# A change to a kernel

A Trainium2 kernel in raw Bass. Each change is traced through the code before it is run; then its result is given, and at the end why.

## The inputs

The reference program's inputs, by name, type and shape:

~~~text
L0_attn_Z_in: float32 [4, 256, 256]
L0_attn_A_l: float32 [32, 32]
L0_attn_r_l: float32 [1]
L0_attn_B_l: float32 [32, 32]
L0_attn_C_l: float32 [32, 32]
L0_ffn_rn_pre1: float32 [256]
L0_ffn_rn_pre2: float32 [256]
L0_ffn_rn_post1: float32 [256]
L0_ffn_rn_post2: float32 [256]
L0_ffn_rn_post: float32 [256]
L0_ffn_w_gate: float32 [256, 1024]
L0_ffn_w_up: float32 [256, 1024]
L0_ffn_w_down: float32 [1024, 256]
L0_ffn_router_w: float32 [256, 8]
L0_ffn_router_scale: float32 [256]
L0_ffn_per_expert_scale: float32 [8]
L0_ffn_we_gate: float32 [8, 256, 128]
L0_ffn_we_up: float32 [8, 256, 128]
L0_ffn_we_down: float32 [8, 128, 256]
L1_attn_w_dkv: float32 [128, 256]
L1_attn_w_q: float32 [256, 256]
L1_attn_w_uk: float32 [256, 128]
L1_attn_w_uv: float32 [256, 128]
L1_attn_w_o: float32 [256, 256]
L1_ffn_wg: float32 [256, 8]
L1_ffn_w1: float32 [8, 128, 256]
L1_ffn_w2: float32 [8, 256, 128]
~~~

## The kernel

This version passes the check below. Parts that the changes do not touch are left out, as marked.

~~~python
from collections import namedtuple
from contextlib import ExitStack
import concourse.bass as bass
from concourse import mybir
F32 = mybir.dt.float32
F32R = mybir.dt.float32r
U32 = mybir.dt.uint32
ALU = mybir.AluOpType
ACT = mybir.ActivationFunctionType
AX = mybir.AxisListType
P = 128
D = 256
TOKENS = 1024
TILES = TOKENS // P
BT = 4
BLK = BT * P
KC = D // P
E = 8
J0 = 8
U0 = J0 + E
U1 = E
LN_EPS = 1e-5
RMS_EPS = 1e-6
ROOT = float(D) ** -0.5
SA = 32
HEADS = 16
HD = D // HEADS
SLOT = 32
SEQ = 256
LAG = 2
STAGES = ["ffn0", "attn0", "ffn0", "ffn1", "attn1", "ffn1"]
WA = 2 * D + 2 * P + D + D + 2 * D
W_Q, W_C, W_K, W_V, W_O = 0, 2 * D, 3 * D, 4 * D, 5 * D
ROWS = 3 * HD
STEP = 64
Stage = namedtuple("Stage", "s kind p k before after d0 d1")
FAR = 3.0e38
NA = 3
N_SETUP = 6
def program(nc, x_in, w0, w1, wr, pre, posts, att0, r0, ident_in, cap_in, iota_in, wa, sel_in, bias_in, out,
            stages=STAGES):
    with ExitStack() as ctx:
        def sb(name, shape, dt=F32):
            return ctx.enter_context(nc.sbuf_tensor(name, shape, dt))
        def sem(name):
            return ctx.enter_context(nc.semaphore(name))
        ps = ctx.enter_context(nc.psum_tensor("ps", [P, 8, 512], F32))
# ... lines 48 to 53 left out
        NST = 2
# ... lines 55 to 68 left out
        macc = sb("macc", [P, BT, D])
        comb = sb("comb", [P, BT, D])
        tmp = sb("tmp", [P, BT, D])
        sq = sb("sq", [P, BT, D], mybir.dt.bfloat16)
# ... lines 73 to 77 left out
        ssq = sb("ssq", [P, 3, BT])
# ... lines 79 to 104 left out
        with ExitStack() as first:
            def sb0(name, shape, dt=F32R):
                return first.enter_context(nc.sbuf_tensor(name, shape, dt))
# ... lines 108 to 156 left out
        al_s = sem("act_lo_ready")
        down_s = sem("down_ready")
        acc_s = sem("moe_accumulated")
        h1_s = sem("hidden1_ready")
        ah1_s = sem("hidden1_hi_ready")
        al1_s = sem("hidden1_lo_ready")
        down1_s = sem("down1_ready")
        lgt_ps_s = sem("logits_t_in_psum")
        lgt_s = sem("logits_t_ready")
        lg_ps_s = sem("logits_in_psum")
        tk = sem("topk_steps")
        lsh_s = sem("logits_shifted")
        lex_s = sem("logits_exp")
        dsq_s = sem("dense_squares")
        msq_s = sem("moe_squares")
        csq_s = sem("sum_squares")
        rms_e_s = sem("rms_eps_added")
        rd_s = sem("dense_rms_ready")
        rm_s = sem("moe_rms_ready")
        rc_s = sem("sum_rms_ready")
        dn_s = sem("dense_normed")
        mn_s = sem("moe_normed")
        comb_s = sem("sum_ready")
        fin_s = sem("ffn_out_ready")
        x_s = [sem(f"x_done{b}") for b in range(2)]
        a0_set = sem("attn0_setup")
        pt_ps_s = sem("attn0_bc_in_psum")
        mt_ps_s = sem("attn0_mt_in_psum")
        mt_s = sem("attn0_mt")
# ... lines 186 to 207 left out
        v_s = sem("v_ready")
        st_ps = sem("stack_in_psum")
        sta_s = sem("stack_by_act")
        std_s = sem("stack_by_dve")
        s_ps = sem("scores_in_psum")
# ... lines 213 to 228 left out
        plan, blocks = [], {"ffn0": 0, "ffn1": 0, "attn0": 0, "attn1": 0}
        for s, kind in enumerate(stages):
# ... lines 231 to 236 left out
        for st in plan:
# ... lines 238 to 240 left out
        def zt_count(p):
            return sum(1 for st in plan if st.kind != "attn0" for b in range(2) if st.p + b <= p)
        def units(st, b, kind):
            return {"ffn0": U0, "ffn1": U1}[kind] * ({"ffn0": st.d0, "ffn1": st.d1}[kind] + b * (st.kind == kind))
        def before(st, b):
            return st.kind if b else st.before
        blocks_before_attn1 = [st.d1 for st in plan if st.kind == "attn1"][0] if "attn1" in stages else 0
        def prepare_at(st, b):
            return 5 if b == 0 else 4
        last_ffn0 = max(st.s for st in plan if st.kind == "ffn0")
        WL = 4
        TK = 11
        by_act = (1, 3)
        def copied(hd):
            mine = [j for j in range(4) if (j in by_act) == (hd % 4 in by_act)]
            return pta_s if hd % 4 in by_act else ptd_s, len(mine) * (hd // 4) + mine.index(hd % 4) + 1
        def pv_bank(g):
            return 2 if g % 8 == 7 else 5
        def turn_bank(hd):
            return (3, 4, 6)[hd % 3]
        def out_bank(n, t):
            return 5 if t and n % 2 else 7
        @block.sync
        def _(sp):
            def load_x(b):
                sp.dma_start(x[:, BT * b:BT * (b + 1), :],
                             x_in[BLK * b:BLK * (b + 1), :].rearrange("(t p) d -> p t d", p=P)).then_inc(x_in_s[b], 16)
            load_x(0)
            for u in range(U0 + U1):
                if u >= NST:
                    sp.wait_ge(w_lo, u - NST + 1)
                src, n = (w0[u], 3 * D) if u < U0 else (w1[u - U0], 2 * D)
                sp.dma_start(stage[:, u % NST, 0:n], src).then_inc(stage_s[u % NST], 16)
                if u == NST - 1:
                    load_x(1)
# ... lines 276 to 287 left out
        def _(pool):
            nc.gpsimd.memset(half[:, :], -0.5).then_inc(setup_pool, 1)
            nc.gpsimd.memset(wr_h[:, :, :, :].bitcast(F32), 0.0).then_inc(setup_pool, 1)
            nc.gpsimd.memset(wr_l[:, :, :, :].bitcast(F32), 0.0).then_inc(setup_pool, 1)
            pool.wait_ge(setup_pool, 1)
            state = {"rms": 0}
            def ln_scale(p):
# ... lines 295 to 297 left out
                if kind == "ffn0":
                    mul, add = 1.0 + RMS_EPS, RMS_EPS * LN_EPS
                else:
                    mul, add = 1.0, LN_EPS
                pool.wait_ge(mv_s, p + 1)
                if p:
                    pool.wait_ge(zs_s, p)
                nc.gpsimd.tensor_scalar(zs_e[:, :], mv[:, :, 1], mul, add, ALU.mult, ALU.add).then_inc(zse_s, 1)
                pool.wait_ge(zse_s, p + 1)
                if p:
                    pool.wait_ge(z_s, p)
                nc.gpsimd.tensor_tensor(zs[:, :], zs_e[:, :], half[:, :], ALU.pow).then_inc(zs_s, 1)
            def rms(i, squares, ready, fb, mul, add):
                pool.wait_ge(squares, fb + 1)
                nc.gpsimd.tensor_scalar(ssq_e[:, i, :], ssq[:, i, :], mul, add, ALU.mult, ALU.add).then_inc(rms_e_s, 1)
                state["rms"] += 1
                pool.wait_ge(rms_e_s, state["rms"])
                nc.gpsimd.tensor_tensor(rinv[:, i, :], ssq_e[:, i, :], half[:, :], ALU.pow).then_inc(ready, 1)
            def moe_rms(fb):
                rms(1, msq_s, rm_s, fb, 1.0 / D, RMS_EPS)
            def sum_rms(fb):
                rms(2, csq_s, rc_s, fb, 4.0 / D, 4.0 * RMS_EPS)
            def hidden_lo(st, b):
                for c in range(U1):
                    n = U1 * (st.k + b) + c
                    slot = (U0 * f0 + n) % NA
                    pool.wait_ge(ah1_s, n + 1)
                    if n >= NA:
                        pool.wait_ge(down1_s, n - NA + 1)
                    nc.gpsimd.tensor_tensor(al[:, slot, :], act32[:, n % 2, :], ah[:, slot, :].bitcast(F32),
                                            ALU.subtract).then_inc(al1_s, 1)
                    if before(st, b) == "ffn0" and c == 1:
                        moe_rms(f0 - 1)
                        pool.wait_ge(mn_s, f0)
                        nc.gpsimd.tensor_tensor(comb[:, :, :], comb[:, :, :], tmp[:, :, :], ALU.add).then_inc(comb_s, 1)
                    if before(st, b) == "ffn0" and c == 4:
                        sum_rms(f0 - 1)
                    if c == prepare_at(st, b):
                        ln_scale(st.p + b + 1)
                    if st.k + b == 1 and c >= U1 - WL and "attn1" in stages:
                        i = c - (U1 - WL)
                        cols = slice(i * WA // WL, (i + 1) * WA // WL)
                        if i == 0:
                            pool.wait_ge(wah_s, 1)
                        nc.gpsimd.tensor_tensor(wa_l[:, cols], wa_raw[:, cols], wa_h[:, cols].bitcast(F32),
                                                ALU.subtract).then_inc(wal_s, 1)
            ln_scale(0)
            for st in plan:
# ... lines 346 to 355 left out
                if st.kind == "ffn1" and st.k == 0 and "attn1" in stages:
                    pool.wait_ge(wal_s, WL)
                    nc.gpsimd.memset(va[:, :, :, :], 0.0).then_inc(wal_s, 1)
                    pool.wait_ge(wal_s, WL + 1)
                    nc.gpsimd.memset(va[:, :, :, HD:HD + 1], 1.0).then_inc(wal_s, 1)
        @block.tensor
        def _(pe):
            def split3(o, lh, ll, rh, rl, start, stop, **kw):
                pe.matmul(o, lh, rh, start=start, stop=False, **kw)
                pe.matmul(o, ll, rh, start=False, stop=False, **kw)
                return pe.matmul(o, lh, rl, start=False, stop=stop, **kw)
            def transposes(p):
                pe.wait_ge(z_s, p + 1)
                if p == 0:
                    pe.wait_ge(ident_s, 16)
                for kc in range(KC):
                    for t in range(BT):
                        mm = pe.transpose(ps[:, kc, t * P:(t + 1) * P], z2[:, p % 2, t, kc * P:(kc + 1) * P],
                                          ident[:, :])
                mm.then_inc(zt_s, 1)
            def logits_t(which, bank, first):
                if first:
                    pe.wait_ge(wr_split, 1)
                for kc in range(KC):
                    mm = split3(ps[:, bank, :], wr_h[:, which, kc, :], wr_l[:, which, kc, :],
                                zh[:, kc, :], zl[:, kc, :], kc == 0, kc == KC - 1)
                mm.then_inc(lgt_ps_s, 1)
            def logits(bank, n):
                pe.wait_ge(lgt_s, n + 1)
                for t in range(BT):
                    mm = pe.transpose(ps[:, bank, t * E:(t + 1) * E], lgt[:, t * P:(t + 1) * P], ident[0:E, 0:E])
                mm.then_inc(lg_ps_s, 1)
            def left_downs(st, b):
                if before(st, b) == "ffn0":
                    for i in (LAG, 1):
                        down0(units(st, b, "ffn0") - i)
                if before(st, b) == "ffn1":
                    for i in (LAG, 1):
                        down1(units(st, b, "ffn1") - i)
            def block_start(st, b):
                if before(st, b) == "ffn0":
                    pe.wait_ge(prod_s, units(st, b, "ffn0") - 1)
                if before(st, b) == "ffn1":
                    pe.wait_ge(ah1_s, units(st, b, "ffn1"))
                if before(st, b) != "attn1":
                    transposes(st.p + b)
                left_downs(st, b)
            def split_ready(p):
                pe.wait_ge(zh_s, zt_count(p))
                pe.wait_ge(zl_s, zt_count(p))
            def ffn0(st):
                k = st.k
                for b in range(2):
                    for c in range(U0):
# ... lines 410 to 424 left out
                        if c == 1:
# ... lines 426 to 428 left out
                            elif fb:
                                pe.wait_ge(acc_s, E * fb - 1)
                            logits_t(0, 6, fb == 0)
                        if c == 3:
# ... lines 433 to 435 left out
            def down0(n):
# ... lines 437 to 439 left out
                if c == 0 and fb:
                    pe.wait_ge(acc_s, E * fb)
                if c == J0 and fb == 0 and "attn0" in stages:
                    pe.wait_ge(a0_set, 3)
# ... lines 444 to 447 left out
                if c >= J0 + 2:
                    pe.wait_ge(acc_s, E * fb + c - J0 - 1)
                base = 4 if c < J0 or (c - J0) % 2 else 6
                for t in range(BT):
                    o = ps[:, base + t // 2, (t % 2) * D:(t % 2 + 1) * D]
                    start = (c == 0 and t % 2 == 0) if c < J0 else True
                    mm = split3(o, ah[:, n % NA, t * P:(t + 1) * P], al[:, n % NA, t * P:(t + 1) * P],
                                w0d_h[:, c, :], w0d_l[:, c, :], start, c >= J0 - 1, skip_group_check=c < J0)
                mm.then_inc(down_s, 1)
            def ffn1(st):
                k = st.k
# ... lines 459 to 492 left out
            def down1(n):
                c, slot = n % U1, (U0 * f0 + n) % NA
                pe.wait_ge(al1_s, n + 1)
                if f0 or n >= 2:
                    pe.wait_ge(acc_s, E * f0 + n - 1)
                if "attn1" in stages and n == U1 * 2:
                    pe.wait_ge(yt_s, 8)
                for t in range(BT):
                    mm = split3(ps[:, 6 - 2 * (n % 2) + t // 2, (t % 2) * D:(t % 2 + 1) * D],
                                ah[:, slot, t * P:(t + 1) * P], al[:, slot, t * P:(t + 1) * P],
                                w1_h[:, c, D:], w1_l[:, c, D:], True, True)
                mm.then_inc(down1_s, 1)
            def attn1(st):
                p = st.p
                for b in range(2):
# ... lines 508 to 532 left out
                    if b:
                        pe.wait_ge(yt_s, 4)
                    for m in range(2):
                        w = W_K + m * P
                        split3(ps[:, 5 + m, :], wa_h[:, w:w + P], wa_l[:, w:w + P], ch[:, :], cl[:, :], True, True)\
                            .then_inc(k_ps, 1)
                    for t in range(BT):
                        mm = split3(ps[:, 7 * (1 - t // 2), (t % 2) * D:(t % 2 + 1) * D], ch[:, t * P:(t + 1) * P],
                                    cl[:, t * P:(t + 1) * P], wa_h[:, W_V:W_V + D], wa_l[:, W_V:W_V + D], True, True)
                    mm.then_inc(v_ps, 1)
                    for s in range(4, HEADS):
                        stack(b, s)
                    pe.wait_ge(sta_s, 8 * (b + 1))
                    pe.wait_ge(std_s, 8 * (b + 1))
                    pe.wait_ge(v_s, b + 1)
                    for hb in range(2 * HEADS):
                        hd = 2 * HEADS * b + hb
                        scores(hd)
                        if hb >= 3:
                            probs_turn(hd - 3)
                        if hb % 4 in (1, 2) and hb >= 8:
                            pv(hd // 4 - 2, hb % 4 - 1)
                        for i, (at, step) in enumerate(zip((7, 9, 12, 14), 2 * (out_back, out_turn, out_project))):
                            if hb == HEADS + at:
                                step(2 * b, i // 3)
                    probs_turn(2 * HEADS * (b + 1) - 3)
                    out_turn(2 * b, 1)
                    probs_turn(2 * HEADS * (b + 1) - 2)
                    for c in range(2):
                        pv(8 * (b + 1) - 2, c)
                    probs_turn(2 * HEADS * (b + 1) - 1)
# ... lines 564 to 572 left out
            def stack(b, s):
                half, i = divmod(s, HEADS // 2)
                m, pair = divmod(i, 4)
                if half == 0:
                    pe.wait_ge(qh_s, 2 * b + m + 1)
                    pe.wait_ge(ql_s, 2 * b + m + 1)
                else:
                    pe.wait_ge(kh_s, 2 * b + m + 1)
                    pe.wait_ge(kl_s, 2 * b + m + 1)
                if s == 2:
                    pe.wait_ge(ql_s, 2 * b + 2)
                if s == 3 and b == 0:
                    pe.wait_ge(acc_s, E * f0 + U1 * blocks_before_attn1)
                if s >= 4:
                    done = (HEADS * b + s - 4) // 2 + 1
                    pe.wait_ge(std_s if s % 2 else sta_s, done)
                hi, lo = (qh, ql) if half == 0 else (kh, kl)
                pe.matmul(ps[:, 1 + s % 4, :], sel[:, 2 * half, pair, :], hi[:, m, :], start=True, stop=False)
                pe.matmul(ps[:, 1 + s % 4, :], sel[:, 2 * half + 1, pair, :], lo[:, m, :], start=False, stop=True)\
                  .then_inc(st_ps, 1)
            def scores(hd):
                t0, h = (hd // HEADS % 2) * SEQ, hd % HEADS
                r0, r1 = STEP * (h % 2), STEP * (h % 2) + ROWS
                if hd >= 3:
                    pe.wait_ge(exp_s, hd - 2)
                pe.matmul(ps[:, hd % 3, 0:P], qs[r0:r1, h // 2, t0:t0 + P], ks[r0:r1, h // 2, t0:t0 + P],
                          start=True, stop=True)
                pe.matmul(ps[:, hd % 3, P:3 * P], qs[r0:r1, h // 2, t0 + P:t0 + 2 * P],
                          ks[r0:r1, h // 2, t0:t0 + 2 * P], start=True, stop=True).then_inc(s_ps, 1)
            def probs_turn(hd):
                pe.wait_ge(exp_s, hd + 1)
                if hd >= 3:
                    pe.wait_ge(*copied(hd - 3))
                for c in range(3):
                    mm = pe.transpose(ps[:, turn_bank(hd), c * P:(c + 1) * P], pb[:, hd % 4, c * P:(c + 1) * P],
                                      ident[:, :])
                mm.then_inc(t_ps, 1)
# ... lines 610 to 623 left out
            def out_back(n, t):
                pe.wait_ge(ot_s, 4 * (n + 1))
                if n:
                    pe.wait_ge(yt_s, 2 * n + t * (1 - n % 2))
                elif t:
                    pe.wait_ge(yt_s, 1)
                else:
                    pe.wait_ge(v_s, 1)
                for g in range(4):
                    mm = pe.transpose(ps[:, out_bank(n, t), g * P:(g + 1) * P], ot[n % 2][:, g, t * P:(t + 1) * P],
                                      ident[:, :])
                mm.then_inc(ob_ps, 1)
            def out_turn(n, t):
                pe.wait_ge(on_s, 2 * n + t + 1)
                for kc in range(KC):
                    mm = pe.transpose(ps[:, out_bank(n, t), kc * P:(kc + 1) * P], on[:, t, kc * P:(kc + 1) * P],
                                      ident[:, :])
                mm.then_inc(o2_ps, 1)
            def out_project(n, t):
                pe.wait_ge(oth_s, 2 * n + t + 1)
                pe.wait_ge(otl_s, 2 * n + t + 1)
                for kc in range(KC):
                    w = W_O + kc * D
                    mm = split3(ps[:, out_bank(n, t), 0:D], oth[:, t, kc, :], otl[:, t, kc, :],
                                wa_h[:, w:w + D], wa_l[:, w:w + D], kc == 0, kc == KC - 1)
                mm.then_inc(y_ps, 1)
            def attn0(st):
                p, k = st.p, st.k
                left_downs(st, 0)
                pe.wait_ge(prod_s, U0 * st.d0)
                for b in range(2):
                    z = z2[:, (p + b) % 2, :, :]
                    pe.wait_ge(z_s, p + b + 1)
                    pe.wait_ge(a0_set, 3)
                    if b:
                        pe.wait_ge(mt_s, k + 2)
                        pe.wait_ge(px_s, k + 2)
                    for i in range(2):
                        for c in range(2):
                            for t in range(2):
                                pe.matmul(ps[:, i, c * D + t * P:c * D + (t + 1) * P],
                                          z[:, 2 * i + t, c * P:(c + 1) * P], m0[:, t, :], start=True, stop=True)
                        pe.matmul(ps[0:SA, 2 + i, 0:D], pt[:, :], z[0:SA, 2 * i, :], start=True, stop=True)\
                          .then_inc(mt_ps_s, 1)
                    if b:
                        pe.wait_ge(att_s, k + 2)
                    else:
                        pe.wait_ge(acc_s, E * st.d0)
                    for i in range(2):
                        pe.wait_ge(px_s, k + 2 * b + i + 1)
                        for c in range(2):
                            mm = pe.matmul(ps[:, 4 + i, c * D:(c + 1) * D], z[0:SA, 2 * i, c * P:(c + 1) * P],
                                           pxs[:, i, :], start=True, stop=True)
                        mm.then_inc(sc_ps_s, 1)
                    if b:
                        pe.wait_ge(x_s[0], st.s + 1)
                        if st.after:
                            pe.wait_ge(mt_s, k + 4)
                            transposes(p + 2)
                    for i in range(2):
                        pe.wait_ge(mt_s, k + 2 * b + i + 1)
                        pe.wait_ge(attz_s, k + 2 * b + i + 1)
                        for dt in range(2):
                            for c in range(2):
                                mm = pe.matmul(ps[:, 6 + i, dt * D:(dt + 1) * D], mt[:, i, c, dt * P:(dt + 1) * P],
                                               att[:, i, c, :], start=c == 0, stop=c == 1)
                        mm.then_inc(o0_s, 1)
# ... lines 691 to 699 left out
        def _(act):
            def weights_hi(u):
                act.wait_ge(stage_s[u % NST], 16 * (u // NST + 1))
                raw = stage[:, u % NST, :]
                if u < U0:
                    if u == 0:
                        act.wait_ge(pre_s, 16)
                    for kc in range(KC):
                        nc.scalar.activation(w0u_h[:, u, kc, :, :], raw[:, kc * D:(kc + 1) * D], ACT.Copy,
                                             scale=pre_c[:, int(u >= J0), kc:kc + 1])
                    nc.scalar.activation(w0d_h[:, u, :], raw[:, 2 * D:3 * D], ACT.Copy).then_inc(w_hi, 1)
                else:
                    nc.scalar.activation(w1_h[:, u - U0, :], raw[:, 0:2 * D], ACT.Copy).then_inc(w_hi, 1)
            def z_hi(p):
                act.wait_ge(zt_s, zt_count(p))
                for kc in range(KC):
                    a = nc.scalar.activation(zh[:, kc, :], ps[:, kc, :], ACT.Copy)
                a.then_inc(zh_s, 1)
            def squares(i, src, wait, before, done, fb):
                act.wait_ge(*wait)
                if before[1]:
                    act.wait_ge(*before)
                for t in range(BT):
                    a = nc.scalar.activation(sq[:, t, :], src(t), ACT.Square, accum_out=ssq[:, i, t:t + 1])
                a.then_inc(done, 1)
            def logits_t_out(n, bank):
                act.wait_ge(lgt_ps_s, n + 1)
                nc.scalar.activation(lgt, ps[0:E, bank, :], ACT.Copy).then_inc(lgt_s, 1)
            def exps(n):
                act.wait_ge(lsh_s, n + 1)
                nc.scalar.activation(lex[:, :, :], lsh[:, :, :], ACT.Exp).then_inc(lex_s, 1)
            def gelu(n):
                act.wait_ge(gu_s, n + 1)
                if n >= 2:
                    act.wait_ge(prod_s, n - 1)
                nc.scalar.activation(gel[:, n % 2, :], ps[:, 2 * (n % 2), :], ACT.Gelu_apprx_tanh).then_inc(gelu_s, 1)
            def act_hi(n):
                act.wait_ge(prod_s, n + 1)
                if n >= NA:
                    act.wait_ge(down_s, n - NA + 1)
                nc.scalar.activation(ah[:, n % NA, :], act32[:, n % 2, :], ACT.Copy).then_inc(ah_s, 1)
            def moe_squares(fb):
                squares(1, lambda t: macc[:, t, :], (acc_s, E * (fb + 1)), (dsq_s, fb + 1), msq_s, fb)
            def sum_squares(fb):
                squares(2, lambda t: comb[:, t, :], (comb_s, fb + 1), (msq_s, fb + 1), csq_s, fb)
            def left_hi(st, b):
                if before(st, b) == "ffn0":
                    act_hi(units(st, b, "ffn0") - 1)
            def ffn0(st):
                p, k = st.p, st.k
                for b in range(2):
                    for c in range(U0):
                        n, fb = U0 * (k + b) + c, k + b
                        if c == 0 and before(st, b) != "attn0":
                            left_hi(st, b)
                            z_hi(p + b)
                        if fb == 0 and c == 0:
# ... lines 757 to 762 left out
                            act_hi(n - 1)
                        if c == 2:
                            logits_t_out(routed["ffn0", fb], 6)
                        gelu(n)
                        if before(st, b) == "ffn0" and c == 2:
                            moe_squares(fb - 1)
                        if before(st, b) == "ffn0" and c == 4:
                            sum_squares(fb - 1)
                        if c == 6:
                            exps(routed["ffn0", fb])
                        if c == J0 + 1:
                            squares(0, lambda t: ps[:, 4 + t // 2, (t % 2) * D:(t % 2 + 1) * D],
                                    (down_s, U0 * fb + J0), (csq_s, fb), dsq_s, fb)
                if st.after is None:
                    act_hi(U0 * (k + 2) - 1)
                    moe_squares(k + 1)
                    sum_squares(k + 1)
            def ffn1(st):
                p, k = st.p, st.k
                for b in range(2):
                    for c in range(U1):
                        n, fb = U1 * (k + b) + c, k + b
                        if c == 0:
                            left_hi(st, b)
                            if before(st, b) != "attn1":
# ... lines 788 to 816 left out
            def attn1(st):
                p = st.p
                for b in range(2):
# ... lines 820 to 833 left out
                    for s in range(0, HEADS, 2):
                        act.wait_ge(st_ps, HEADS * b + s + 1)
                        dst = (qs if s < HEADS // 2 else ks)[:, s % (HEADS // 2), :]
                        nc.scalar.activation(dst, ps[:, 1 + s % 4, :], ACT.Copy).then_inc(sta_s, 1)
                    for hb in range(2 * HEADS):
                        hd = 2 * HEADS * b + hb
# ... lines 840 to 863 left out
            def probs_t(hd):
                act.wait_ge(t_ps, hd + 1)
                if hd >= 8:
                    act.wait_ge(pv_ps, hd // 4 - 1)
                nc.scalar.activation(pbt[:, hd // 4 % 2, hd % 4, :], ps[:, turn_bank(hd), 0:3 * P], ACT.Copy)\
                  .then_inc(pta_s, 1)
            def out_t(g):
                act.wait_ge(pv_ps, g + 1)
                if g >= 8:
                    act.wait_ge(ob_ps, 2 * (g // 4 - 1))
                nc.scalar.activation(ot[g // 4 % 2][:, g % 4, :], ps[:, pv_bank(g), g % 2 * SEQ:(g % 2 + 1) * SEQ], ACT.Copy).then_inc(ot_s, 1)
            def out_hi(n, t):
                act.wait_ge(o2_ps, 2 * n + t + 1)
                nc.scalar.activation(oth[:, t, :, :].rearrange("p c q -> p (c q)"), ps[:, out_bank(n, t), 0:D], ACT.Copy)\
                  .then_inc(oth_s, 1)
            def attn0(st):
                k = st.k
                left_hi(st, 0)
                moe_squares(st.d0 - 1)
                for b in range(2):
                    for i in range(2):
                        n = k + 2 * b + i
                        act.wait_ge(mt_ps_s, n + 1)
                        if b:
                            act.wait_ge(o0_s, n - 1)
                        elif i == 0:
                            act.wait_ge(prod_s, U0 * st.d0)
                        nc.scalar.activation(mt[:, i, :, :], ps[:, i, :], ACT.Copy).then_inc(mt_s, 1)
                    for i in range(2):
                        n = k + 2 * b + i
                        act.wait_ge(sc_ps_s, n + 1)
                        if n == k:
                            act.wait_ge(al_s, U0 * st.d0)
                        nc.scalar.activation(att[:, i, :, :], ps[:, 4 + i, :], ACT.Relu).then_inc(att_s, 1)
                    if b == 0:
                        sum_squares(st.d0 - 1)
                if st.after:
                    z_hi(st.p + 2)
            act.dma_start(pre_c[:, :, :], pre).then_inc(pre_s, 16)
            act.dma_start(ident[:, :], ident_in).then_inc(ident_s, 16)
            act.dma_start(wr_raw[:, :, :, :], wr).then_inc(const_s, 16)
            act.dma_start(a0[:, :], att0).then_inc(const_s, 16)
            act.dma_start(r0c[:, :], r0.partition_broadcast(P)).then_inc(const_s, 16)
            act.dma_start(cap_c[:, :], cap_in).then_inc(const_s, 16)
            act.dma_start(iota_b[:, :], iota_in.partition_broadcast(P)).then_inc(const_s, 16)
            act.dma_start(post_b[:, :], posts.partition_broadcast(P)).then_inc(const_s, 16)
            if "ffn0" in stages:
                weights_hi(0)
            for st in plan:
                {"ffn0": ffn0, "ffn1": ffn1, "attn0": attn0, "attn1": attn1}[st.kind](st)
        @block.vector
        def _(dve):
            steps = {"tk": 0}
            step = sem("setup_dve")
            V = nc.vector
# ... lines 919 to 932 left out
            def router_weights():
                dve.wait_ge(const_s, 16 * N_SETUP)
                dve.wait_ge(pre_s, 16)
                dve.wait_ge(setup_pool, 3)
                for kc in range(KC):
                    V.tensor_scalar(wr_raw[:, 0, kc, :], wr_raw[:, 0, kc, :], pre_c[:, 2, kc:kc + 1], ROOT,
                                    ALU.mult, ALU.mult).then_inc(step, 1)
                dve.wait_ge(step, KC)
                V.tensor_copy(wr_h[:, :, :, 0:E], wr_raw[:, :, :, :]).then_inc(step, 1)
                dve.wait_ge(step, 1 + KC)
                V.tensor_tensor(wr_l[:, :, :, 0:E], wr_raw[:, :, :, :], wr_h[:, :, :, 0:E].bitcast(F32),
                                ALU.subtract).then_inc(wr_split, 1)
# ... lines 945 to 973 left out
            def z_lo(p):
                dve.wait_ge(zh_s, zt_count(p))
                for kc in range(KC):
                    i = V.tensor_tensor(zl[:, kc, :], ps[:, kc, :], zh[:, kc, :].bitcast(F32), ALU.subtract)
                i.then_inc(zl_s, 1)
            def tstep(i):
                i.then_inc(tk, 1)
                steps["tk"] += 1
            def tdone():
                dve.wait_ge(tk, steps["tk"])
# ... lines 984 to 1005 left out
            def expert_weights(n, kind, slot):
# ... lines 1007 to 1020 left out
                else:
                    V.tensor_scalar(gs1[:, :, :], gs[:, :, :], 1.0, None, ALU.add).then_inc(step, 1)
                    steps["f1"] = steps.get("f1", 0) + 1
                    dve.wait_ge(step, 1 + KC + 2 * steps["f1"] - 1)
# ... lines 1025 to 1027 left out
                assert steps["tk"] == TK * (n + 1)
            def accumulate(sums, ready, count, total, e, base, slot, n_tk):
                dve.wait_ge(ready, count)
                if e == 0:
                    dve.wait_ge(tk, n_tk)
                if total:
                    dve.wait_ge(acc_s, total)
                for t in range(BT):
                    o = ps[:, base + t // 2, (t % 2) * D:(t % 2 + 1) * D]
# ... lines 1037 to 1039 left out
                    else:
                        i = V.scalar_tensor_tensor(sums[:, t, :], o, a, sums[:, t, :], ALU.mult, ALU.add)
                i.then_inc(acc_s, 1)
            def acc0(n):
                fb, c = divmod(n, U0)
                if c < J0:
                    return
                e = c - J0
                if e == 0 and fb:
                    dve.wait_ge(mn_s, fb)
                accumulate(macc, down_s, n + 1, E * fb + e, e, 6 if e % 2 == 0 else 4, fb % 2,
                           TK * (routed["ffn0", fb] + 1))
            def product(n):
                dve.wait_ge(gelu_s, n + 1)
                if n >= 2:
                    dve.wait_ge(ah_s, n - 1)
                    dve.wait_ge(al_s, n - 1)
                V.tensor_tensor(act32[:, n % 2, :], gel[:, n % 2, :], ps[:, 2 * (n % 2) + 1, :], ALU.mult)\
                 .then_inc(prod_s, 1)
            def act_lo(n):
                dve.wait_ge(ah_s, n + 1)
                if n >= NA:
                    dve.wait_ge(down_s, n - NA + 1)
                V.tensor_tensor(al[:, n % NA, :], act32[:, n % 2, :], ah[:, n % NA, :].bitcast(F32), ALU.subtract)\
                 .then_inc(al_s, 1)
            def dense_norm(fb):
                dve.wait_ge(rd_s, fb + 1)
                if fb:
                    dve.wait_ge(fin_s, fb)
                for t in range(BT):
                    i = V.scalar_tensor_tensor(comb[:, t, :], ps[:, 4 + t // 2, (t % 2) * D:(t % 2 + 1) * D],
                                               rinv[:, 0, t:t + 1], post_b[:, 0:D], ALU.mult, ALU.mult)
                i.then_inc(dn_s, 1)
            def moe_norm(fb):
                dve.wait_ge(rm_s, fb + 1)
                dve.wait_ge(dn_s, fb + 1)
                if fb:
                    dve.wait_ge(x_s[(fb - 1) % 2], x_count(fb - 1))
                for t in range(BT):
                    i = V.scalar_tensor_tensor(tmp[:, t, :], macc[:, t, :], rinv[:, 1, t:t + 1],
                                               post_b[:, D:2 * D], ALU.mult, ALU.mult)
                i.then_inc(mn_s, 1)
                if fb < f0 - 1 or plan[-1].kind == "ffn0":
                    dve.wait_ge(mn_s, fb + 1)
                    V.tensor_tensor(comb[:, :, :], comb[:, :, :], tmp[:, :, :], ALU.add).then_inc(comb_s, 1)
            def finish0(fb, b):
                dve.wait_ge(rc_s, fb + 1)
                dve.wait_ge(comb_s, fb + 1)
                for t in range(BT):
                    i = V.scalar_tensor_tensor(tmp[:, t, :], comb[:, t, :], rinv[:, 2, t:t + 1],
                                               post_b[:, 2 * D:3 * D], ALU.mult, ALU.mult)
                i.then_inc(fin_s, 1)
                dve.wait_ge(fin_s, fb + 1)
                xb = x[:, BT * b:BT * (b + 1), :]
                V.tensor_tensor(xb, xb, tmp[:, :, :], ALU.add).then_inc(x_s[b], 1)
            def x_count(fb):
                return [st.s for st in plan if st.kind == "ffn0" and st.k == fb // 2 * 2][0] + 1
            def left_lo(st, b):
                left_acc(st, b, 3)
                if before(st, b) == "ffn0":
                    act_lo(units(st, b, "ffn0") - 1)
            def left_acc(st, b, i, later=False):
                if before(st, b) == "ffn0":
                    acc0(units(st, b, "ffn0") - i)
                if before(st, b) == "ffn1":
                    acc1(units(st, b, "ffn1") - i, later)
            def prepare(p, part):
                if p < norms:
                    (normalise if part else ln_stats)(p)
# ... lines 1109 to 1188 left out
            def stage_of(fb):
                return [st.s for st in plan if st.kind == "ffn1" and st.k == fb // 2 * 2][0]
            def acc1(n, later=False):
                fb, e = divmod(n, U1)
                b = fb % 2
                if e == 0 and fb:
                    dve.wait_ge(x_s[1 - b], stage_of(fb - 1) + 1)
                elif e == 0 and f0:
                    dve.wait_ge(prod_s, U0 * f0)
                if e == 0 and fb == 2 and "attn1" in stages:
                    dve.wait_ge(ob_ps, 6)
                accumulate(macc1, down1_s, n + 1, E * f0 + n, e, 6 - 2 * (n % 2), b, TK * (routed["ffn1", fb] + 1))
                if e == E - 1 and not later:
                    finish1(fb)
            def finish1(fb):
                b = fb % 2
                dve.wait_ge(acc_s, E * f0 + U1 * (fb + 1))
                xb = x[:, BT * b:BT * (b + 1), :]
                V.scalar_tensor_tensor(xb, macc1[:, :, :], 0.5, xb, ALU.mult, ALU.add).then_inc(x_s[b], 1)
            def attn1(st):
                p = st.p
                for b in range(2):
# ... lines 1211 to 1215 left out
                    for m in range(2):
                        dve.wait_ge(qh_s, 2 * b + m + 1)
                        V.scalar_tensor_tensor(ql[:, m, :], ps[:, 2 + m, :], -(HD ** -0.5), qh[:, m, :].bitcast(F32),
                                               ALU.mult, ALU.subtract).then_inc(ql_s, 1)
                        if b:
                            for t in range(2):
# ... lines 1222 to 1239 left out
                    for t in range(BT):
                        v = ps[:, 7 * (1 - t // 2), (t % 2) * D:(t % 2 + 1) * D].rearrange("p (h d) -> p h d", d=HD)
                        i = V.tensor_copy(va[:, t, :, 0:HD], v)
                    i.then_inc(v_s, 1)
                    for s in range(5, HEADS, 2):
                        stack_out(b, s)
# ... lines 1246 to 1270 left out
            def stack_out(b, s):
                dve.wait_ge(st_ps, HEADS * b + s + 1)
                V.tensor_copy((qs if s < HEADS // 2 else ks)[:, s % (HEADS // 2), :], ps[:, 1 + s % 4, :])\
                 .then_inc(std_s, 1)
            def bias_min(hd):
                dve.wait_ge(s_ps, hd + 1)
                if hd >= 4:
                    dve.wait_ge(exp_s, hd - 3)
                if hd == 0:
                    dve.wait_ge(sel_in_s, 32)
                for c, (lo, hi) in enumerate(((0, P), (P, 3 * P))):
                    s = ps[:, hd % 3, lo:hi]
                    i = V.tensor_tensor_reduce(s, s, bias[:, lo:hi], 1.0, FAR, ALU.add, ALU.min,
                                               nmin[:, hd % 4, c:c + 1])
                i.then_inc(sm_s, 1)
            def probs_t(hd):
                dve.wait_ge(t_ps, hd + 1)
                if hd >= 8:
                    dve.wait_ge(pv_ps, hd // 4 - 1)
                V.tensor_copy(pbt[:, hd // 4 % 2, hd % 4, :], ps[:, turn_bank(hd), 0:3 * P]).then_inc(ptd_s, 1)
            def out_norm(n, t):
                c = 2 * n + t + 1
                dve.wait_ge(ob_ps, c)
                if c > 2:
                    dve.wait_ge(o2_ps, c - 2)
                o = ps[:, out_bank(n, t), :].rearrange("p (h s) -> p h s", s=SLOT)
                V.reciprocal(rec[:, t, :], o[:, :, HD]).then_inc(rec_s, 1)
                dve.wait_ge(rec_s, c)
                V.tensor_tensor(on[:, t, :].rearrange("p (h d) -> p h d", d=HD), o[:, :, 0:HD],
                                rec[:, t, :].rearrange("p (h o) -> p h o", o=1).broadcast_to([P, HEADS, HD]),
                                ALU.mult).then_inc(on_s, 1)
            def out_lo(n, t):
                dve.wait_ge(oth_s, 2 * n + t + 1)
                V.tensor_tensor(otl[:, t, :, :].rearrange("p c q -> p (c q)"), ps[:, out_bank(n, t), 0:D],
                                oth[:, t, :, :].rearrange("p c q -> p (c q)").bitcast(F32), ALU.subtract)\
                 .then_inc(otl_s, 1)
            def out_add(p, n, t):
                c = 2 * n + t + 1
                dve.wait_ge(y_ps, c)
                xt = x[:, 2 * n + t, :]
                V.tensor_tensor(xt, xt, ps[:, out_bank(n, t), 0:D], ALU.add).then_inc(yt_s, 1)
                if t == 1 and n % 2:
                    dve.wait_ge(yt_s, c)
                    V.memset(mark[:, :], 0.0).then_inc(x_s[n // 2], 1)
            def attn0_setup():
                dve.wait_ge(const_s, 16 * N_SETUP)
                for t in range(2):
                    i = V.tensor_scalar(m0[:, t, :], ident[:, :], r0c[:, 0:1], None, ALU.mult)
                i.then_inc(a0_set, 1)
                dve.wait_ge(a0_set, 1)
                V.tensor_copy(m0[0:SA, 0, 0:SA], a0[:, 0:SA]).then_inc(a0_set, 1)
                dve.wait_ge(pt_ps_s, 1)
                V.tensor_copy(pt[:, :], ps[0:SA, 7, 0:SA]).then_inc(a0_set, 1)
            def attn0(st):
                p, k = st.p, st.k
                left_lo(st, 0)
                left_acc(st, 0, 2)
                left_acc(st, 0, 1)
                for b in range(2):
                    z = z2[:, (p + b) % 2, :, :]
                    for i in range(2):
                        n = k + 2 * b + i
                        dve.wait_ge(mt_ps_s, n + 1)
                        if b:
                            dve.wait_ge(sc_ps_s, n - 1)
                        V.tensor_copy(pxs[:, i, :], ps[0:SA, 2 + i, 0:D]).then_inc(px_s, 1)
                    if b == 0:
                        moe_norm(st.d0 - 1)
                    for i in range(2):
                        xb = x[:, 4 * b + 2 * i:4 * b + 2 * i + 2, :]
                        V.tensor_tensor(xb, xb, z[:, 2 * i:2 * i + 2, :], ALU.add).then_inc(xz_s, 1)
                    for i in range(2):
                        dve.wait_ge(att_s, k + 2 * b + i + 1)
                        V.tensor_tensor(att[96:P, i, 1, D - 1:D], att[96:P, i, 1, D - 1:D], cap_c[96:P, :], ALU.min)\
                         .then_inc(attz_s, 1)
                    if b == 0:
                        finish0(st.d0 - 1, 1)
                        prepare(p + 1, 0)
                        prepare(p + 1, 1)
                    elif st.after:
                        z_lo(p + 2)
                    for i in range(2):
                        n = k + 2 * b + i
                        dve.wait_ge(o0_s, n + 1)
                        dve.wait_ge(xz_s, n + 1)
                        xb = x[:, 4 * b + 2 * i:4 * b + 2 * i + 2, :]
                        V.tensor_tensor(xb, xb, ps[:, 6 + i, :].rearrange("p (t d) -> p t d", t=2), ALU.add)\
                         .then_inc(x_s[b] if i else upd_s, 1)
                    if b == 0:
                        prepare(p + 2, 0)
                        prepare(p + 2, 1)
            if "ffn0" not in stages:
                router_weights()
            prepare(0, 0)
            prepare(0, 1)
            for st in plan:
                if st.kind == "ffn0" and st.k == 0:
                    weights_lo(0)
                {"ffn0": ffn0, "ffn1": ffn1, "attn0": attn0, "attn1": attn1}[st.kind](st)
def kernel(**inputs):
    import numpy as np
    import concourse.bacc as bacc
    from concourse.bass_utils import run_bass_kernel_spmd
    a = {k: np.asarray(v) for k, v in inputs.items()}
    f = {k[7:]: v for k, v in a.items() if k.startswith("L0_ffn_")}
    dense = [f[n].reshape(KC, P, J0, P) for n in ("w_gate", "w_up")]
    dense = np.stack(dense).transpose(3, 2, 1, 0, 4)
    moe = [f[n].reshape(E, KC, P, P) for n in ("we_gate", "we_up")]
    moe = np.stack(moe).transpose(1, 3, 2, 0, 4)
    down = np.concatenate([f["w_down"].reshape(J0, P, D), f["we_down"]])
    w0 = np.concatenate([np.concatenate([dense, moe]).reshape(U0, P, 2 * D), down], axis=2)
    w1u = a["L1_ffn_w1"].reshape(E, P, KC, P).transpose(0, 3, 2, 1).reshape(E, P, D)
# ... lines 1383 to 1402 left out
    arrays = {
        "x": a["L0_attn_Z_in"].reshape(TOKENS, D), "w0": w0, "w1": w1, "wr": wr, "pre": pre, "posts": posts,
        "att0": att0, "r0": a["L0_attn_r_l"], "ident": np.eye(P, dtype=np.float32), "cap": cap,
        "iota": np.tile(np.arange(E, dtype=np.float32), BT), "wa": wa, "sel": sel, "bias": bias,
# ... lines 1407 to 1409 left out
    args = [nc.dram_tensor(f"in_{k}_dram", v.shape, mybir.dt.from_np(v.dtype), kind="ExternalInput").ap()
            for k, v in arrays.items()]
    out = nc.dram_tensor("out_dram", (TOKENS, D), F32, kind="ExternalOutput").ap()
# ... lines 1413 to 1416 left out
~~~

## The check

Each version is built for the chip and then run in the instruction-level simulator with its race detector on. The run must end, and the outputs must be finite and agree with the reference within bounds. A version can fail by a data race, a semaphore race, a deadlock, NaN or inf, wrong values, a read of memory that it has not written, or a refusal by the build. The simulator fills memory that was never written with NaN and refuses most reads of bytes that still belong to an earlier tile.

## Change 1, to the kernel above

~~~diff
--- before.py
+++ after.py
@@ -542,12 +542,16 @@
                     mm.then_inc(v_ps, 1)
                     for s in range(4, HEADS):
                         stack(b, s)
-                    pe.wait_ge(sta_s, 8 * (b + 1))
-                    pe.wait_ge(std_s, 8 * (b + 1))
-                    pe.wait_ge(v_s, b + 1)
                     for hb in range(2 * HEADS):
                         hd = 2 * HEADS * b + hb
+                        for s in (HEADS // 2 + hb // 2, HEADS - 5 + hb if hb in (1, 2) else 0):
+                            if hb < HEADS:
+                                pe.wait_ge(std_s if s % 2 else sta_s, 8 * b + s // 2 + 1)
                         scores(hd)
+                        if hb == 2:
+                            pe.wait_ge(sta_s, 8 * (b + 1))
+                            pe.wait_ge(std_s, 8 * (b + 1))
+                            pe.wait_ge(v_s, b + 1)
                         if hb >= 3:
                             probs_turn(hd - 3)
                         if hb % 4 in (1, 2) and hb >= 8:
~~~

### Trace

1. The diff has one file and one hunk, inside `attn1` on the tensor queue.
 - Removed: three waits after the stack loop, `sta_s >= 8(b+1)`, `std_s >= 8(b+1)` and `v_s >= b+1`.
 - Added before `scores(hd)`: for hb < 16, waits for the copy of s = 8 + hb//2. At hb 1 and 2 there are also waits for s = 12 and 13; elsewhere the second entry is s = 0.
 - Added after `scores` at hb = 2: the three removed waits.
 - Touched: PSUM banks 0, 1 and 2 (scores), banks 1 to 4 (stacks), banks 0 and 7 (v), and SBUF `qs`, `ks` and `va`. No shapes change.

2. Counts of the new waits. The even stacks are copied by `act` in `for s in range(0, HEADS, 2)`, each adding 1 to `sta_s`, so s is number 8b + s//2 + 1. Odd stacks add to `std_s`; `stack_out` is printed for s = 5 to 15, and the passing total 8(b+1) means that 1 and 3 are also counted, in lines partly left out. The formula fits both semaphores. For b = 0, s = 12 needs `sta_s` 7 and s = 13 needs `std_s` 7.

3. Are the SBUF operands written before the early scores read them? Scores for hb reads slot h//2 of `qs` and `ks`.
 - `ks` slot h//2 is stack 8 + h//2: hb 0 and 1 wait for s = 8, hb 2 and 3 for s = 9, and hb 15 for s = 15. These agree.
 - `qs` slots 0 to 7 are stacks 0 to 7. `stack(b, 14)` waits for `sta_s` (16b+10)//2+1 = 8b+6, which covers s up to 10. `stack(b, 15)` waits for `std_s` 8b+6, which covers s up to 11.
 Both waits precede scores on the tensor queue, so the operands are ready.

4. Can the v copy still be reading bank 0 when scores(0) writes it? The v matmuls with t = 2, 3 use `7 * (1 - t // 2)` = bank 0, and the `v_s` wait now comes after the third scores. In the vector block the v copies come before `for s in range(5, HEADS, 2)`. Stack 15 has waited for `std_s` 8b+6, the copy of s = 11, which comes later on the same queue. The Trainium skill's PSUM page calls that engine's queue strict FIFO, and its Vector page says a next op does not start until the pipe empties, with an early-start exception for an op that is not held. The listing itself signals four v copies by the last one's increment, and several copies separate v from s = 11. The suspicion closes on that later increment.

5. Banks for b = 0. Scores uses `hd % 3` with hd = hb.
 - hb 0: bank 0, settled in step 4.
 - hb 1: bank 1, last held stack 12 (1 + 12%4 = 1); `sta_s` 7 is awaited.
 - hb 2: bank 2, last held stack 13; `std_s` 7 is awaited.
 The first block is ordered.

6. Banks for b = 1. Here hd = 32 + hb, and 32 % 3 = 2, so the rotation is shifted.
 - hb 0: hd = 32, bank 2. The loop tuple is (8, 0), which gives `sta_s >= 13` and `sta_s >= 9`. Neither concerns `std_s`.
 - hb 1: hd = 33, bank 0; s = 12 is awaited, though bank 1 is not written here.
 - hb 2: hd = 34, bank 1; it waits for s = 13, with s = 12 already awaited.
 So the s = 13 wait comes two scores after the first write of bank 2.

7. Does anything else order scores(32) after the copy of stack 13? That copy is `V.tensor_copy(... ps[:, 1 + s % 4, :])` on bank 2, and it brings `std_s` to 8 + 6 + 1 = 15. The largest earlier tensor wait on `std_s` is stack 15's, (16+11)//2+1 = 14, which is the copy of s = 11. `exp_s >= 30` inside `scores` concerns block 0's heads, before these stacks. The `sta_s` waits belong to another engine, and the copy of s = 8 precedes stack 13. Nothing orders the pair.

8. Timing makes it reachable. When `std_s` reaches 14, the vector engine turns to s = 13 and reads 512 columns of PSUM, while the tensor engine runs only stack 15's two matmuls before scores(32) writes columns 0 to 383 of bank 2. The PSUM page states that such an overlap is not arbitrated. The lost data would be `ks` slot 5.

9. Remaining places. `probs_turn` starts at hb = 3, after the full waits, so banks 3, 4 and 6 are guarded, and `va` is read only later by `pv`. No cycle appears: the awaited copies depend only on stacks already issued.

10. Forecast: the first fault met is the unordered write of bank 2 by scores(32) against the vector copy of stack 13 in the second block. Missing ordering is what the race detector reports, ahead of any wrong values that it could cause.

Verdict before the run: it fails with a data race (chance of passing: 4 in 100).

### Result

The version failed with a data race.

~~~text
PsumBankConflict: PSUM bank conflict (core 0): DVE READ(ps) and the earlier PE WRITE(ps) both use PSUM bank 2, partitions 0-31, and nothing orders them: the earlier instruction is PE instruction #2403 and engine DVE is only synchronized with PE instructions through #2397.
Prior Instruction I-3398 :  PE Matmult out=[dt.float32@ps_set+1152:[[4096, 128], [1, 256]]] in=[dt.float32r@ks_set:[[4096, 48], [1, 256]], dt.float32r@qs_set+128:[[4096, 48], [1, 128]]] start_tensor_calc=True stop_tensor_calc=True tile_size=(64, 128) tile_position=(0, 0)  update:S[scores_in_psum]++1
Current Instruction I-7080 : DVE TensorCopy wait:S[stack_in_psum]>=30 out=[dt.float32r@ks_set+2560:[[4096, 128], [1, 512]]] in=[dt.float32@ps_set+1024:[[4096, 128], [1, 512]]]  update:S[stack_by_dve]++1
~~~

## Trying a fix

Steps 6 and 7 found this. I-7080, with stack_in_psum>=30, copies stack 13 of block 1; I-3398, ending at ps+1152, belongs to scores(32), both in bank 2. The stack waits must follow hd % 3 instead of hb, so bank 1 awaits stack 12 and bank 2 awaits stack 13.

~~~diff
--- before.py
+++ after.py
@@ -545,5 +545,5 @@
                     for hb in range(2 * HEADS):
                         hd = 2 * HEADS * b + hb
-                        for s in (HEADS // 2 + hb // 2, HEADS - 5 + hb if hb in (1, 2) else 0):
+                        for s in (HEADS // 2 + hb // 2, HEADS - 5 + hd % 3 if hb < 3 and hd % 3 else 0):
                             if hb < HEADS:
                                 pe.wait_ge(std_s if s % 2 else sta_s, 8 * b + s // 2 + 1)
~~~

Block 0 keeps its waits. In block 1, scores(32) waits for std_s 15, and scores(34) for sta_s 15; both copies depend only on stacks already issued, so no cycle arises. Scores(33) writes bank 0 without v_s, resting on std_s 14, which follows the v copies on the vector queue, as block 0 rested on std_s 6. The remaining risk is an ordering fault in left-out lines around block 1 that the first fault hid. Chance of passing: 91 in 100.

The patched version passed the check.

The pass confirms that the reported pair was the fault, and the patch cures it. It gives up the overlap of scores(32), and of scores(33) queued behind it, with stack 13's copy; the first three scores stay ahead of the full waits. The patched version was not run on a chip. "ending at ps+1152" is wrong: the write starts there. "must follow hd % 3" is too strong, since the full waits would do.

## Why change 1 failed

The rule is that two engines need an order between accesses to one PSUM bank and quadrant; the message and the Trainium skill's PSUM page give it. Before the change, `pe.wait_ge(std_s, 8 * (b + 1))` ahead of all scores supplied it, with 16 in block 1. The page says that a collision raises status 1004 and can return wrong data, so results on a chip can be wrong when the two overlap (not run).

The trace in hindsight. The forecast was right, by the true cause; steps 6 and 7 decided it and hold. PE numbers #2397 and #2403 fit stack 13's second matmul, then two matmuls each for stacks 14 and 15 and for the scores. Step 2 inferred the copies of stacks 1 and 3 from the total 8(b+1), because their lines are partly left out. Step 4's doubt about bank 0 is borne out by no run: the patched version still has no `v_s` wait ahead of the first three scores, and it passed. Lost data in `ks` slot 5 is likely, not run. No second fault showed.

To carry over. When one wait over all banks is split into waits per bank, compute the bank of each first write in every outer trip: a rotation of 3 over 32 heads starts block 1 at bank 2, so waits fitted to block 0 guard the wrong bank.
